# A change to a kernel

A Trainium2 kernel in raw Bass. Each change is traced through the code before it is run; then its result is given, and at the end why.

## The inputs

The reference program's inputs, by name, type and shape:

~~~text
x: float32 [2048, 512]
src: int32 [67584]
dst: int32 [67584]
edge_attr_16: float32 [67584, 16]
edge_weight: float32 [67584]
L0_gnn_Wq: float32 [512, 512]
L0_gnn_bq: float32 [512]
L0_gnn_Wk: float32 [512, 512]
L0_gnn_bk: float32 [512]
L0_gnn_Wv: float32 [512, 512]
L0_gnn_bv: float32 [512]
L0_gnn_Wo: float32 [512, 512]
L0_gnn_bo: float32 [512]
L0_gnn_We: float32 [16, 8]
L0_gnn_be: float32 [8]
L1_gnn_W1: float32 [512, 512]
L1_gnn_b1: float32 [512]
L1_gnn_W2: float32 [512, 512]
L1_gnn_b2: float32 [512]
L1_gnn_W3: float32 [512, 512]
L1_gnn_b3: float32 [512]
L2_gnn_W: float32 [512, 512]
L2_gnn_b: float32 [512]
L3_gnn_weight: float32 [512, 512]
~~~

## The kernel

This version passes the check below. Parts that the changes do not touch are left out, as marked.

~~~python
import math
from contextlib import ExitStack
import numpy as np
import concourse.bass as bass
from concourse import mybir
from concourse.alu_op_type import AluOpType as ALU
F32, F32R, BF16, F16 = mybir.dt.float32, mybir.dt.float32r, mybir.dt.bfloat16, mybir.dt.float16
I32, U32 = mybir.dt.int32, mybir.dt.uint32
ACT = mybir.ActivationFunctionType
AX = mybir.AxisListType
P = 128
N = 2048
# ... lines 13 to 18 left out
NT = N // P
KT = D // P
# ... lines 21 to 24 left out
GPC = NGRAPH // GROUPS
# ... lines 26 to 30 left out
BATCH = HGRAPH
NBATCH = P // BATCH
# ... lines 33 to 61 left out
def prep_memory(nc, keep, m):
# ... lines 63 to 108 left out
    m.cnt, m.ones, m.end, m.first = (small[0:NGRAPH, i * GN:(i + 1) * GN] for i in range(4))
# ... lines 110 to 119 left out
PREP_SEMS = ("in_columns indexed in_wq in_wk scaled h_first in_part3 in_src in_dst in_next in_w in_we in_be out_rec next_filled iota ident_made consts own_edge diag fields hot hist "
             "turn turned bias_mm bias_sum cnt binned low row base viol viol_row flag_row flag_all span span_row first "
             "most most_row most_one most_all mask graph_of starts_mm padded var std pool dve "
             + " ".join(f"in_attr{i}" for i in range(5)) + " " + " ".join(f"in_x{i}" for i in range(4)))
def prep_sp(nc, io, keep, m, s):
    sp = nc.sync
# ... lines 126 to 131 left out
    with nc.allow_non_contiguous_dma(reason="the first of each partition's edges"):
# ... lines 133 to 135 left out
    for i in range(4):
        sp.dma_start(m.x_all[:, 4 * i:4 * i + 4], x_view[:, 4 * i:4 * i + 4, :]).then_inc(s[f"in_x{i}"], 16)
    sp.wait_ge(s["padded"], 1)
    sp.dma_start(io["rec_dram"][E:E + WHALF, :].rearrange("e f -> (e f)").unsqueeze(0), m.pad[:]).then_inc(s["out_rec"], 16)
    for t in range(2):
        sp.dma_start(keep.h[:, t], x_view[:, t, :]).then_inc(keep.first[f"in_x{t}"], 16)
# ... lines 142 to 202 left out
        pool.iota(keep.d0[rows], pattern=[[1, CPT], [2 * GN, HGRAPH]], base=half * GN, channel_multiplier=0, **exact).then_inc(s["pool"], 1)
        pool.wait_ge(s["pool"], 9 + 3 * half)
        pool.iota(keep.iota_cnt[rows], pattern=[[1, CCOLS]], base=-half * NT, channel_multiplier=0, **exact).then_inc(s["pool"], 1)
# ... lines 206 to 214 left out
def prep_act(nc, io, keep, m, s):
# ... lines 216 to 223 left out
    for k in range(TGROUPS):
# ... lines 225 to 229 left out
        if k == TGROUPS // 2:
            act.wait_ge(s["hist"], HSTEPS)
            act.dma_start(keep.build.wq_raw, weight_view(io["L0_gnn_Wq"])).then_inc(s["in_wq"], 16)
    for i, tiles in enumerate((slice(0, PER), slice(PER, NT))):
        act.wait_ge(s["var"], i + 1)
        act.sqrt(keep.rstd[:, tiles], keep.rstd[:, tiles]).then_inc(s["std"], 1)
        if i == 0:
            build_act(nc, io, keep, keep.build, keep.first, True, "early")
def prep_pe(nc, io, keep, m, s):
# ... lines 239 to 291 left out
    pe.wait_ge(s["first"], 1)
    pe.wait_ge(s["graph_of"], 1)
    for z in range(2):
        mm = pe.matmul(m.start_ps[:, z], m.graph_of[:, z], m.first, start=True, stop=True)
# ... lines 296 to 302 left out
    build_pe(nc, io, keep, keep.build, keep.first, True, "turns")
# ... lines 304 to 307 left out
def prep_dve(nc, io, keep, m, s):
# ... lines 309 to 338 left out
    def norm_part(i):
        dve.wait_ge(s[f"in_x{i}"], 16)
# ... lines 341 to 406 left out
    dve.scalar_tensor_tensor(m.first, m.end, -1.0, m.cnt, ALU.add, ALU.subtract).then_inc(s["first"], 1)
# ... lines 408 to 434 left out
    settle(largest(8))
    dve.tensor_reduce(m.most[:, 0:1], m.group_max, axis=AX.X, op=ALU.max).then_inc(s["most"], 1)
    norm(0)
    for i in range(1, 4):
        op = norm_part(i)
        if i == 1:
            dve.wait_ge(s["most_row"], 1)
            dve.tensor_reduce(m.most_one, m.most_row, axis=AX.X, op=ALU.max).then_inc(s["most_one"], 1)
    variances(1, op)
    dve.wait_ge(s["most_all"], 1)
    settle(dve.tensor_copy(m.most_all, m.most_ps))
    settle(dve.tensor_scalar(m.exponent, m.most_all.bitcast(I32), 23, None, ALU.logical_shift_right))
    settle(dve.tensor_scalar(m.exponent, m.exponent, 16, None, ALU.max))
    up, down = keep.scale[:, 0:2].bitcast(I32), keep.scale[:, 2:4].bitcast(I32)
    dve.tensor_scalar(up, m.exponent, -1, 268, ALU.mult, ALU.add)
    settle(dve.tensor_scalar(down, m.exponent, -14, None, ALU.add))
    dve.tensor_scalar(keep.scale[:].bitcast(I32), keep.scale[:].bitcast(I32), 23, None, ALU.logical_shift_left)
    norm(1)
def edge_prep(nc, io, keep):
    s, m = keep.prep, Space()
    prep_memory(nc, keep, m)
    assert m.used <= AT_H
    prep_sp(nc, io, keep, m, s)
    prep_pool(nc, io, keep, m, s)
    prep_act(nc, io, keep, m, s)
    prep_pe(nc, io, keep, m, s)
    prep_dve(nc, io, keep, m, s)
CW = 3 * CCOLS
HP = 2 * H
SLABS = NT // 2
SCOLS = 2 * P
WORK = 3
STAGES = 4
def chunk_place(m, c):
    if c < LAST - 2:
        return m.w_new[:, c % 2]
    return m.stage[:, c % 2 * 2:c % 2 * 2 + 2].rearrange("p b n -> p (b n)")
def chunk_mark(c, first_round):
    if first_round and c >= LAST - 4:
        late = c - (LAST - 4)
        if late % 2 == 1:
            return "new_late", late // 2 + 1
        return "new", LAST - 4 + late // 2 + 1
    return "new", c + 1
def build_memory(nc, keep, m):
    place = placer(nc, keep)
    hots = keep.x[:].rearrange("p t d -> p (t d)").bitcast(F16)
    n_src, n_eb, n_cw, n_tile = (2 * BATCH * c for c in (P, NT * HP, CW, 2 * NT))
    m.eb_parts = place("eb_parts", [P, 2, P, HP], F16, AT_EB)
    m.w_slab = place("w_slab", [P, 2, 4, BATCH * CCOLS], F32, AT_SLAB)
    m.fields = place("fields", [P, FIELDS, P], F32, AT_REST + 5632)
    m.h_t = place("h0_t", [P, 2, KT, SCOLS], F16, AT_REST + 11264)
    m.keys = place("keys", [P, 2, 2, P, 2], BF16, AT_REST + 15360)
    m.ints = place("ints", [P, 3, P], I32, AT_REST + 17408)
    m.w_parts = place("w_parts", [P, 2, P, 2, 2], F16, AT_REST + 18944)
    m.w_spare = place("w_spare", [P, D], F32, AT_REST + 20992)
    m.w_new = place("w_new", [P, 2, 512], F32, AT_REST + 23552)
    m.stage = place("stage", [P, STAGES, SCOLS], F32, AT_REST + 27648)
    m.hot_src = hots[:, 0:n_src].rearrange("p (z g c) -> p z g c", z=2, g=BATCH)
    m.hot_eb = hots[:, n_src:n_src + n_eb].rearrange("p (z g c) -> p z g c", z=2, g=BATCH)
    m.hot_cw = hots[:, n_src + n_eb:n_src + n_eb + n_cw].rearrange("p (z g c) -> p z g c", z=2, g=BATCH)
    m.hot_tile = hots[:, n_src + n_eb + n_cw:n_src + n_eb + n_cw + n_tile].rearrange("p (z g t two) -> p z g t two", z=2, g=BATCH, two=2)
    m.h_slab = keep.h[:].rearrange("p b d -> p (b d)").bitcast(F16).rearrange("p (z k n) -> p z k n", z=2, k=KT), m.h_t[:]
# ... lines 498 to 504 stand in the diff
    m.work_ps, m.bias_ps = keep.banks[:, 0:WORK], keep.banks[:, 7]
    m.cw_ps = keep.banks[:, WORK:7].rearrange("p b (g c) -> p (b g) c", c=P)
    m.deg_ps = m.cw_ps[0:2 * GTILES, 0:GROUPS, CW:P]
BUILD_SEMS = "got read turned copied keyed parts hots batch bias_done slab added biased chunk new dve store0 store1"
FIRST_SEMS = "new_late"
LATER_SEMS = "indexed old0 old1"
PROJECT_SEMS = "in_x0 in_x1 relued h_turned h_copied h_low out_h in_h0 in_h1 proj projected "
PROJECT_SEMS += "w_squared w_total w_read w_high w_low in_part0 in_part1 in_part2 " + " ".join(
    f"out_p{i}" for i in range(STAGES))
LAST = GTILES * NBATCH
# ... lines 515 to 536 stand in the diff
def projections(first_round):
    pieces = {n: [] for n in range(LAST)}
    if not first_round:
        return pieces
    number, n = 0, SLAB_START
    def add(place, slab, parts):
        nonlocal number
        for c in parts:
            pieces[place].append(("q" if c < KT else "k", number, slab, c % KT))
            number += 1
    pieces["turns"], pieces["early"], pieces["start"] = [("h", 0), ("h", 1)], [], []
    add("early", 0, (0, 1))
    add("start", 0, (2, 3, 4, 5))
    pieces["start"].append(("total", 0))
    add(1, 0, (6, 7))
    pieces[1] += [("h", 2), ("h", 3)]
# ... lines 553 to 566 stand in the diff
        for _ in range(min(VALUES_OF_BATCH[n % NBATCH], 2 * NT - j)):
            pieces[n].append(("v", number, j // 2, j % 2))
            number += 1
            j += 1
        n += 1
    assert n < LAST
    return pieces
def work_slots(first_round):
    marks, uses = [], {}
    def use(key, mark):
        n = len(marks)
        uses[key] = n % WORK, marks[n - WORK] if n >= WORK else None
        marks.append(mark)
    pieces = projections(first_round)
    def use_pieces(place):
        for piece in pieces[place]:
            if piece[0] == "h":
                use(piece, ("h_copied" if piece[1] < 2 else "h_low", piece[1] + 1))
            elif piece[0] == "total":
                use(piece, ("w_read", 2 * piece[1] + 1))
            else:
                use(piece, ("projected", piece[1] + 1))
    if first_round:
        use_pieces("turns")
        use_pieces("early")
    for f in range(FGROUPS):
        use(("fields", 0, f), ("turned", f + 1))
    if first_round:
        use_pieces("start")
    for n in range(LAST):
        t, i = divmod(n, NBATCH)
        use_pieces(n)
        if n >= 4:
            use(("chunk", n - 4), chunk_mark(n - 4, first_round))
        if t + 1 < GTILES and i == 3:
            for f in range(FGROUPS):
                use(("fields", t + 1, f), ("turned", FGROUPS * (t + 1) + f + 1))
    for c in range(LAST - 4, LAST):
        use(("chunk", c), chunk_mark(c, first_round))
    return uses
def build_pool(nc, io, keep, m, s, first_round):
    pool = nc.gpsimd
    records = io["rec_dram"].rearrange("e f -> (e f)").unsqueeze(1)
    if not first_round:
        pool.wait_ge(s["indexed"], 1)
    for t in range(1 if first_round else 0, GTILES):
        if t > 0:
            pool.wait_ge(s["read"], FGROUPS * t)
        if first_round and t == 1:
            clear_prep(pool, keep, s)
        for z in range(2):
            pool.indirect_dma_start(keep.gathered[:, z, :], None, records,
                                    bass.IndirectOffsetOnAxis(ap=keep.idx[:, 2 * t + z:2 * t + z + 1], axis=0)).then_inc(s["got"], 16)
def clear_prep(pool, keep, s):
    pool.wait_ge(s["turned"], FGROUPS)
    pool.wait_ge(s["hots"], 1)
    pool.wait_ge(s["out_h"], 16)
    pool.wait_ge(s["w_high"], KT)
    nums = sorted(x.num for x in keep.prep.values())
    assert nums == list(range(nums[0], nums[0] + len(nums)))
    pool.sem_clear(range(nums[0], nums[-1] + 1))
EARLY = 2 * BATCH
def unit_parts(t, first_round):
# ... lines 630 to 632 left out
def build_dve(nc, io, keep, m, s, first_round):
# ... lines 634 to 654 left out
    def residual(t, piece=0):
# ... lines 656 to 668 left out
    def first_low():
        dve.wait_ge(keep.prep["h_first"], 1)
# ... lines 671 to 693 left out
    def weight_low(j):
        dve.wait_ge(s["w_high"], j + 1)
        which = j // KT
        dve.scalar_tensor_tensor(part_of(keep, j, 1), part_place(m, j), keep.w_powers[:, which:which + 1], part_of(keep, j, 0),
                                 ALU.mult, ALU.subtract).then_inc(s["w_low"], 1)
    def hots(n, turned=()):
        t, i = divmod(n, NBATCH)
# ... lines 701 to 729 left out
        dve.tensor_tensor(m.hot_eb[:, z].rearrange("p g (t c) -> p g t c", t=NT), values, tiles, ALU.mult).then_inc(s["hots"], 1)
    def evacuate(n):
        if not first_round:
            out = keep.bias[:].rearrange("p (h t) m -> p t h m", h=H)[:, :, :, n]
            dve.wait_ge(s["bias_done"], n + 1)
            dve.tensor_tensor(out, m.bias_ps[:, 0:NT * H].rearrange("p (t h) -> p t h", h=H), out, ALU.add).then_inc(s["biased"], 1)
        if n % NBATCH == 0:
            dve.wait_ge(s["slab"], n + 1)
            part = CPT // GROUPS
            op = dve.tensor_tensor(keep.deg[:].rearrange("q b (g c) -> q b g c", c=part), m.deg_ps.rearrange("q g (c b) -> q b g c", c=part),
                                   keep.deg[:].rearrange("q b (g c) -> q b g c", c=part), ALU.add)
            if first_round:
                op.then_inc(s["added"], 1)
        if not first_round:
            dve.wait_ge(s["slab"], n + 1)
            for c in range(GROUPS):
                to_count = keep.count[:, :, c, n].rearrange("p s (b h) -> p b h s", h=2)
                sums = m.cw_ps[:, 4 * c:4 * c + 4, 0:CCOLS].rearrange("p b (h s) -> p b h s", h=2)
                op = dve.tensor_tensor(to_count, sums, to_count, ALU.add)
            op.then_inc(s["added"], 1)
    def copy_late(c):
        bank, _ = uses["chunk", c]
        dve.wait_ge(s["chunk"], c + 1)
        if c < LAST - 2:
            dve.wait_ge(s[f"store{c % 2}"], 16 * (c // 2))
        else:
            for i in range(STAGES):
                dve.wait_ge(s[f"out_p{i}"], 16 * (4 * NT + 2 * NT) // STAGES)
        dve.tensor_scalar(chunk_place(m, c), m.work_ps[:, bank], keep.scale[:, 3:4], None, ALU.mult).then_inc(s["new_late"], 1)
    def add_weights(c):
        bank, _ = uses["chunk", c]
        dve.wait_ge(s["chunk"], c + 1)
        dve.wait_ge(s[f"old{c % 2}"], 16 * (c // 2 + 1))
        if c >= 2:
            dve.wait_ge(s[f"store{c % 2}"], 16 * (c // 2))
        dve.scalar_tensor_tensor(m.w_new[:, c % 2], m.work_ps[:, bank], keep.scale[:, 3:4], m.w_old[:, c % 2],
                                 ALU.mult, ALU.add).then_inc(s["new"], 1)
    if not first_round:
        dve.tensor_scalar(keep.idx_f[:], keep.starts[:], float(E), float(FIELDS), ALU.min, ALU.mult).then_inc(s["dve"], 1)
        k += 1
        dve.wait_ge(s["dve"], k)
        dve.tensor_copy(keep.idx[:], keep.idx_f[:]).then_inc(s["indexed"], 1)
        dve.tensor_scalar(keep.starts[:], keep.starts[:], float(WHALF), None, ALU.add)
    pieces = projections(first_round)
    prep_keys(0)
    residual(0)
    hots(0)
    if first_round:
        first_low()
    for n in range(LAST):
        t, i = divmod(n, NBATCH)
        if n + 1 < LAST:
            hots(n + 1, [piece[1] for piece in pieces[n] if piece[0] == "h" and n > 1])
        if first_round and n == 0:
            weight_powers(0)
            residual(0, 1)
        if first_round and n == SECOND_TOTAL:
            weight_powers(1)
        if t + 1 < GTILES:
            if i == 4:
                prep_keys(t + 1)
            if i == 5:
                residual(t + 1)
# ... lines 793 to 805 stand in the diff
            add_weights(c)
        elif c % 2 == 1:
            copy_late(c)
def build_act(nc, io, keep, m, s, first_round, stage=None):
    act = nc.scalar
    uses, pieces = work_slots(first_round), projections(first_round)
    scale = float(HD) ** -0.5
    def copy_fields(t):
        for f in range(FGROUPS):
            bank, _ = uses["fields", t, f]
            n = min(4, FIELDS - 4 * f)
            act.wait_ge(s["read"], FGROUPS * t + f + 1)
            if t:
                act.wait_ge(s["parts"], part_count(t - 1, 0, first_round) if t > 1 else len(unit_parts(0, first_round)))
            act.copy(m.fields[:, 4 * f:4 * f + n, :],
                     m.work_ps[:, bank, 0:n * P].rearrange("p (f g) -> p f g", f=n)).then_inc(s["turned"], 1)
    def copy_part(t, piece=0):
        z, units = t % 2, unit_parts(t, first_round)[piece]
        weight = m.fields[:, 2, units].unsqueeze(2).to_broadcast([P, units.stop - units.start, 2])
        biases = m.fields[:, 3:FIELDS, units].rearrange("p h u -> p u h")
        act.wait_ge(s["turned"], FGROUPS * (t + 1))
        if t >= 2:
            act.wait_ge(s["hots"], NBATCH * (t - 1))
        act.activation(m.w_parts[:, z, units, 0], weight, ACT.Copy, scale=keep.scale[:, 1:2])
        act.activation(m.eb_parts[:, z, units, 0:H], biases, ACT.Copy, scale=keep.scale[:, 0:1]).then_inc(s["copied"], 1)
    def copy_weights(c):
        bank, _ = uses["chunk", c]
        act.wait_ge(s["chunk"], c + 1)
        if 2 <= c < LAST - 2:
            act.wait_ge(s[f"store{c % 2}"], 16 * (c // 2))
# ... lines 836 to 843 stand in the diff
            act.wait_ge(s["bias_done"], n + 1)
            act.copy(keep.bias[:].rearrange("p (h t) m -> p t h m", h=H)[:, :, :, n],
                     m.bias_ps[:, 0:NT * H].rearrange("p (t h) -> p t h", h=H)).then_inc(s["biased"], 1)
        act.wait_ge(s["batch"], n + 1)
        if first_round:
            to_count = keep.count[:, :, :, n].rearrange("p s c (b h) -> p s c b h", h=2)
            act.copy(to_count, m.cw_ps[:, :, 0:CCOLS].rearrange("p (c b) (h s) -> p s c b h", c=GROUPS, h=2))
# ... lines 851 to 856 stand in the diff
        act.wait_ge(s[f"in_x{t % 2}"], 16 * (t // 2 + 1))
        act.activation(keep.h[:, t % 2], keep.h[:, t % 2], ACT.Relu, bias=keep.shift[:, t:t + 1],
                       scale=keep.rstd[:, t:t + 1]).then_inc(s["relued"], 1)
    def copy_turned(t):
        bank, _ = uses["h", t]
        act.wait_ge(s["h_turned"], t + 1)
        if t >= 2:
            act.wait_ge(s["out_h"], 16 * (t // 2))
        out = m.h_first[:] if t < 2 else m.h_t[:, 0]
        act.copy(out[:, :, t % 2 * P:(t % 2 + 1) * P], m.work_ps[:, bank].rearrange("p (k n) -> p k n", k=KT)).then_inc(s["h_copied"], 1)
    def square(which):
        act.wait_ge(keep.prep[("in_wq", "in_wk")[which]], 16)
# ... lines 869 to 875 stand in the diff
            act.wait_ge(s["w_read"], 4 if j == 2 * KT else 2)
# ... lines 877 to 883 stand in the diff
            last = max(piece[1] for n in range(LAST) for piece in pieces[n] if piece[0] == "q")
            act.wait_ge(s["proj"], last + 1)
        which = j // KT
        act.activation(part_of(keep, j, 0), part_place(m, j), ACT.Copy, scale=keep.w_powers[:, which:which + 1]).then_inc(s["w_high"], 1)
    def copy_projected(piece):
        kind, w, at, c = piece
        bank, _ = uses[piece]
        out, result = m.stage[:, w % STAGES], m.work_ps[:, bank, 0:SCOLS]
        whole = kind != "v" and at == 0
        act.wait_ge(s["proj"], w + 1)
        if w >= STAGES:
            act.wait_ge(s[f"out_p{w % STAGES}"], 16 * (w // STAGES))
        if kind == "q":
            act.activation(out, result, ACT.Identity, bias=keep.bq_col[:, c:c + 1],
                           scale=scale / H_SCALE if whole else keep.w_undo[:, 0:1]).then_inc(s["projected"], 1)
        elif kind == "k":
            act.activation(out, result, ACT.Identity, bias=keep.bk_col[:, c:c + 1],
                           scale=1.0 / H_SCALE if whole else keep.w_undo[:, 1:2]).then_inc(s["projected"], 1)
        else:
            act.activation(out, result, ACT.Copy, scale=keep.w_undo[:, 2:3]).then_inc(s["projected"], 1)
    if stage == "early":
        act.wait_ge(keep.prep["in_columns"], 48)
        act.mul(keep.bq_col[:], keep.bq_col[:], scale).then_inc(keep.prep["scaled"], 1)
        act.wait_ge(keep.prep["scaled"], 1)
        act.wait_ge(keep.normed, 1)
        relu(0)
        relu(1)
        copy_turned(0)
        copy_turned(1)
        square(0)
        for piece in pieces["early"]:
            copy_projected(piece)
        return
    copy_fields(0)
    if first_round:
        act.wait_ge(keep.normed, 2)
    for piece in range(len(unit_parts(0, first_round))):
        copy_part(0, piece)
    if first_round:
        for i, piece in enumerate(pieces["start"][:KT]):
            copy_projected(piece)
            if i == 1:
                act.copy(m.h_t[:, 0], m.h_first[:]).then_inc(keep.prep["h_first"], 1)
                square(1)
        relu(2)
        relu(3)
    for n in range(LAST):
        t, i = divmod(n, NBATCH)
        for piece in pieces[n]:
            if piece[0] == "h":
                copy_turned(piece[1])
            elif piece[0] != "total":
                copy_projected(piece)
        if first_round and n == 1:
            for j in range(KT):
                weight_high(j)
        copy_sums(n)
        if first_round and n in SQUARES:
            square_quarter(SQUARES[n])
# ... lines 943 to 949 stand in the diff
                copy_fields(t + 1)
                copy_part(t + 1)
        if n + 1 < LAST:
            for piece in pieces[n + 1]:
                if piece[0] == "h" and n > 0:
                    relu(piece[1])
    if first_round:
        for c in range(LAST - 4, LAST, 2):
            copy_weights(c)
def build_pe(nc, io, keep, m, s, first_round, stage=None):
    pe = nc.tensor
    uses, pieces = work_slots(first_round), projections(first_round)
    def turn_fields(t):
        if first_round and t == 0:
            pe.wait_ge(keep.got, 32)
        else:
            pe.wait_ge(s["got"], 32 * (t if first_round else t + 1))
        view = keep.gathered[:].rearrange("p z (e f) -> p f (z e)", f=FIELDS)
        for f in range(FGROUPS):
            bank, free = uses["fields", t, f]
            if free:
                pe.wait_ge(s[free[0]], free[1])
            n = min(4, FIELDS - 4 * f)
            for i in range(n):
                mm = pe.transpose(m.work_ps[:, bank, i * P:(i + 1) * P], view[:, 4 * f + i], keep.ident[:])
            mm.then_inc(s["read"], 1)
    def turn_weights(c):
        q = c // 4
        bank, free = uses["chunk", c]
        if free:
            pe.wait_ge(s[free[0]], free[1])
        if c % 4 == 0:
            pe.wait_ge(s["slab"], 4 * q + 4)
        tiles = m.w_slab[:, q % 2].rearrange("p c (u s) -> p s (c u)", s=NT)
        for i in range(4):
            mm = pe.transpose(m.work_ps[:, bank, i * P:(i + 1) * P], tiles[:, c % 4 * 4 + i], keep.ident[:])
        mm.then_inc(s["chunk"], 1)
    def turn_h(t):
        bank, free = uses["h", t]
        if free:
            pe.wait_ge(s[free[0]], free[1])
        pe.wait_ge(s["relued"], t + 1)
        for k in range(KT):
            mm = pe.transpose(m.work_ps[:, bank, k * P:(k + 1) * P], keep.h[:, t % 2, k * P:(k + 1) * P], keep.ident[:])
        mm.then_inc(s["h_turned"], 1)
    def project(piece):
        kind, w, at, c = piece
        bank, free = uses[piece]
        if free:
            pe.wait_ge(s[free[0]], free[1])
        out, cols = m.work_ps[:, bank, 0:SCOLS], slice(c * P, (c + 1) * P)
        passes = [(0, k, 0) for k in range(KT)] + [(1, k, 0) for k in range(KT)] + [(0, k, 1) for k in range(KT)]
        if kind == "v":
            slab, tile = divmod(at, 2)
            if at % 2 == 0 and c == 0:
                pe.wait_ge(s[f"in_h{slab % 2}"], 16 * (slab // 2 + 1))
            if at == 0 and c == 0:
                pe.wait_ge(s["w_low"], 3 * KT)
            for n, (zw, k, zh) in enumerate(passes):
                mm = pe.matmul(out, m.h_slab[slab % 2][:, zh, k, tile * P:(tile + 1) * P], keep.wq[:, zw, k, c * SCOLS:(c + 1) * SCOLS],
                               start=n == 0, stop=n == len(passes) - 1)
        elif at == 0:
            if c == 0 and kind == "q":
                pe.wait_ge(keep.prep["in_wq"], 16)
                pe.wait_ge(s["h_copied"], 2)
            if c == 0 and kind == "k":
                pe.wait_ge(keep.prep["in_wk"], 16)
            for k in range(KT):
                mm = pe.matmul(out, (m.wq_raw if kind == "q" else m.wk_raw)[:, k, cols], m.h_first[:, k, :], start=k == 0, stop=k == KT - 1)
        else:
            if c == 0 and kind == "q":
                pe.wait_ge(s["h_low"], 2 * at + 2)
            if at == 1 and c == 0:
                pe.wait_ge(s["w_low"], KT if kind == "q" else 2 * KT)
# ... lines 1024 to 1026 left out
        mm.then_inc(s["proj"], 1)
# ... lines 1028 to 1037 left out
    def added(n):
        return n // NBATCH + 1 if first_round else n + 1
    if stage == "turns":
        for piece in pieces["turns"]:
            turn_h(piece[1])
        return
    if first_round:
        for piece in pieces["early"]:
            project(piece)
    turn_fields(0)
    if first_round:
        for piece in pieces["start"][:KT]:
            project(piece)
        total(pieces["start"][KT])
    for n in range(LAST):
        t, i = divmod(n, NBATCH)
        z = n % 2
        for piece in pieces[n]:
            if piece[0] == "h":
                turn_h(piece[1])
            elif piece[0] == "total":
                total(piece)
            else:
                project(piece)
        pe.wait_ge(s["hots"], n + 1)
        if n:
            pe.wait_ge(s["biased"], n)
        for g in range(BATCH):
            parts = m.hot_eb[:, z, g].rearrange("p (t two h) -> p two t h", two=2, h=H)
            for part in range(2):
                mm = pe.matmul(m.bias_ps[:, 0:NT * H], m.hot_src[:, z, g], parts[:, part], start=g == part == 0,
                               stop=g == BATCH - 1 and part == 1)
        mm.then_inc(s["bias_done"], 1)
        if n:
            pe.wait_ge(s["slab"], n)
            pe.wait_ge(s["added"], added(n - 1))
        if i == 0:
            pe.matmul(m.deg_ps, keep.half_of[:, GTILES - 1 - t:3 * GTILES - 1 - t], keep.match[:], start=True, stop=True)
        for g in range(BATCH):
            pe.matmul(m.cw_ps[:, g, 0:2 * CCOLS], m.hot_src[:, z, g], m.hot_cw[:, z, g, 0:2 * CCOLS], start=True, stop=False)
            mm = pe.matmul(m.cw_ps[:, g, CCOLS:2 * CCOLS], m.hot_src[:, z, g], m.hot_cw[:, z, g, 2 * CCOLS:CW], start=False, stop=True)
        mm.then_inc(s["batch"], 1)
        if n >= 4:
            turn_weights(n - 4)
        if t + 1 < GTILES and i == 3:
            turn_fields(t + 1)
    for c in range(LAST - 4, LAST):
        turn_weights(c)
def build_sp(nc, io, keep, m, s, first_round):
    sp = nc.sync
    pieces = projections(first_round)
    x_view = io["x"].rearrange("(t p) d -> p t d", p=P)
    def load_old(c):
        sp.dma_start(m.w_old[:, c % 2], io["weight_dram"][c // 4, :, c % 4 * 512:(c % 4 + 1) * 512]).then_inc(s[f"old{c % 2}"], 16)
    def store_chunk(c):
        sp.wait_ge(s[chunk_mark(c, first_round)[0]], chunk_mark(c, first_round)[1])
        if not first_round and c + 2 < LAST:
            load_old(c + 2)
        place = chunk_place(m, c) if first_round else m.w_new[:, c % 2]
        sp.dma_start(io["weight_dram"][c // 4, :, c % 4 * 512:(c % 4 + 1) * 512], place).then_inc(s[f"store{c % 2}"], 16)
    def load_x(t):
        if t >= 2:
            sp.wait_ge(s["h_turned"], t - 1)
# ... lines 1101 to 1107 stand in the diff
        sp.wait_ge(s["projected"], w + 1)
        if kind == "v":
            place = io["v_dram"][at * P:(at + 1) * P, c * SCOLS:(c + 1) * SCOLS]
        else:
# ... lines 1112 to 1125 stand in the diff
    if first_round:
        sp.wait_ge(keep.got, 32)
        sp.dma_start(m.wk_raw, weight_view(io["L0_gnn_Wk"])).then_inc(keep.prep["in_wk"], 16)
        for piece in pieces["early"]:
            store_piece(piece)
        load_x(2)
        load_x(3)
        for j in range(KT):
            load_part(j)
        for piece in pieces["start"][:2]:
            store_piece(piece)
        sp.wait_ge(s["h_low"], 2)
        sp.dma_start(io["h_dram"][0], m.h_t[:]).then_inc(s["out_h"], 16)
        for piece in pieces["start"][2:KT]:
            store_piece(piece)
    else:
        load_old(0)
        load_old(1)
    for n in range(LAST):
        for piece in pieces[n]:
            if piece[0] == "h":
                t = piece[1]
                if t % 2 == 1:
                    sp.wait_ge(s["h_low"], t + 1)
                    sp.dma_start(io["h_dram"][t // 2], m.h_t[:]).then_inc(s["out_h"], 16)
# ... lines 1151 to 1160 stand in the diff
                        sp.wait_ge(s[f"out_p{i}"], 16 * (2 * KT // STAGES))
                    sp.dma_start(keep.qk_first, io["qk_dram"][0]).then_inc(keep.attention_sems["in_qk0"], 16)
                if piece[0] == "v" and piece[2] % 2 == 1 and piece[3] == 1 and piece[2] // 2 + 2 < SLABS:
                    load_h(piece[2] // 2 + 2)
                if piece[0] == "v" and piece[2] == NT - 1 and piece[3] == 1:
                    sp.dma_start(keep.wo[:], weight_view(io["L0_gnn_Wo"])).then_inc(keep.attention_sems["in_wo"], 16)
                if piece[0] == "v" and piece[2] == NT - 3 and piece[3] == 1:
                    for i in range(STAGES):
                        sp.wait_ge(s[f"out_p{i}"], 16 * ((2 * KT * SLABS + 4) // STAGES))
                    sp.dma_start(keep.h[:], io["v_dram"][0:2 * P, :].rearrange("(j p) d -> p j d", p=P)).then_inc(keep.attention_sems["in_v0"], 16)
        if first_round and n == LAST - 1:
            sp.wait_ge(s["hots"], LAST)
            load_second_keys(nc, io, keep, keep.attention_sems["in_qk1"])
# ... lines 1174 to 1181 stand in the diff
        store_chunk(c)
    if not first_round:
        await_stores(sp, s)
def load_second_keys(nc, io, keep, landed):
    nc.sync.dma_start(keep.qk_second, io["qk_dram"][1]).then_inc(landed, 16)
def await_stores(sp, s):
    for z in range(2):
        sp.wait_ge(s[f"store{z}"], 16 * (LAST // 2))
def build_round(nc, io, keep, m, s, first_round):
    build_sp(nc, io, keep, m, s, first_round)
    build_pool(nc, io, keep, m, s, first_round)
    build_act(nc, io, keep, m, s, first_round)
    build_pe(nc, io, keep, m, s, first_round)
    build_dve(nc, io, keep, m, s, first_round)
def build_matrices(nc, io, keep):
    pool, sp = nc.gpsimd, nc.sync
    m, first, later = keep.build, keep.first, keep.later
    for engine in (nc.sync, nc.gpsimd, nc.scalar, nc.tensor, nc.vector):
        engine.wait_ge(keep.counted, 1)
    rounds = nc.values_load(keep.rounds[0:1, :], min_val=1, max_val=ROUNDS_MAX)
    build_round(nc, io, keep, m, first, True)
    nums = sorted(later[n].num for n in later)
    assert nums == list(range(nums[0], nums[0] + len(nums)))
    with nc.If(rounds > 1):
        await_stores(sp, first)
        sp.wait_ge(keep.attention_sems["in_qk1"], 16)
        nc.all_engine_barrier()
        with nc.Fori(1, rounds):
            build_round(nc, io, keep, m, later, False)
            nc.all_engine_barrier()
            pool.dma_reset(range(nums[0], nums[-1] + 1))
            pool.sem_clear(range(nums[0], nums[-1] + 1))
            nc.all_engine_barrier()
        load_second_keys(nc, io, keep, keep.again)
        sp.wait_ge(keep.again, 16)
        nc.all_engine_barrier()
def attention_memory(nc, keep, m):
    place = placer(nc, keep)
    m.qk = keep.qk_first, keep.qk_second
    m.v = keep.h[:], place("v", [P, 2, D], F32, AT_REST + 15360)[:]
    m.prob = place("prob", [P, 4, D + GN], F32, AT_REST)
    m.stats = place("stats1", [P, 8 * NT], F32, AT_REST + 9216)
    m.row_max, m.row_sum = (place(name, [P, 2, H], F32, AT_REST + 9728 + 64 * i) for i, name in enumerate(("row_max", "row_sum")))
    m.prob_t = place("prob_t", [P, 2, D], F32, AT_REST + 11264)
    m.bo_row = place("bo_row", [P, D], F32, AT_REST + 20992)
    m.att_t = place("att_t", [P, KT, P], F32, AT_REST + 23552)
    m.moments = m.stats[:, 6 * NT:8 * NT].rearrange("p (t two) -> p t two", two=2)
    m.wo_ps, m.av_ps, m.pt_ps = (keep.banks[:, 2 * i:2 * i + 2] for i in range(3))
    m.s_ps = keep.banks[:, 6:8].rearrange("p o (j n) -> p o j n", j=2)
ATTENTION_SEMS = ("in_wo in_bo plus wo score score_read lowered exped prob turned copied_prob weighed copied_av wo_done var std normed dve "
                  "in_qk0 in_qk1 in_v0 in_v1 out_deg in_deg deg deg_root dis own_dis dis_made dis_rowed " + " ".join(f"in_x{i}" for i in range(SLABS)) + " " + " ".join(f"out_x{i}" for i in range(4)))
SHORT = NT - 3
FIRST = -4
def attention_periods():
    return range(FIRST, NT + 1)
def is_tile(t):
    return 0 <= t < NT
def attention_sp(nc, io, keep, layers, m, s, ls):
    sp = nc.sync
    x_view = io["x"].rearrange("(t p) d -> p t d", p=P)
    v_view = io["v_dram"].rearrange("(t p) d -> p t d", p=P)
    def load_qk(slab):
        sp.dma_start(m.qk[slab % 2], io["qk_dram"][slab]).then_inc(s[f"in_qk{slab % 2}"], 16)
    def load_v(slab):
        sp.dma_start(m.v[slab % 2], v_view[:, 2 * slab:2 * slab + 2]).then_inc(s[f"in_v{slab % 2}"], 16)
    def load_x(slab):
        sp.dma_start(keep.x[:, 2 * slab:2 * slab + 2, :], x_view[:, 2 * slab:2 * slab + 2, :]).then_inc(s[f"in_x{slab}"], 16)
    sp.wait_ge(keep.first["batch"], LAST)
    load_x(0)
    sp.wait_ge(keep.first["slab"], LAST)
# ... lines 1252 to 1254 left out
    for t in attention_periods():
        slab, odd = divmod(t + 4, 2)
        if odd and slab + 2 < SLABS:
# ... lines 1258 to 1266 left out
        if t == 1:
            sp.wait_ge(keep.first["biased"], LAST)
            await_stores(sp, keep.first)
# ... lines 1270 to 1275 left out
        if t == 5:
            sp.wait_ge(keep.first["chunk"], LAST)
            sp.dma_start(layers.w_raw[:], weight_view(io[LAYERS[0]])).then_inc(ls["in_w"], 16)
        slab, odd = divmod(t + 1, 2)
        if is_tile(t + 1) and odd and slab + 2 < SLABS:
# ... lines 1281 to 1284 left out
def attention_pool(nc, io, keep, m, s):
    pool = nc.gpsimd
    pool.wait_ge(s["in_bo"], 16)
    for t in range(NT):
        pool.wait_ge(s[f"in_x{t // 2}"], 16)
        pool.wait_ge(s["prob"], t + 1)
        pool.tensor_tensor(keep.x[:, t, :], keep.x[:, t, :], m.bo_row[:], ALU.add).then_inc(s["plus"], 1)
def attention_act(nc, io, keep, layers, m, s, tools):
# ... lines 1293 to 1302 left out
    def copy_mixed(t):
# ... lines 1304 to 1306 left out
        else:
            act.wait_ge(keep.first["store0"], 16 * (LAST // 2))
# ... lines 1309 to 1344 left out
def attention_pe(nc, io, keep, m, s, tools):
    pe = nc.tensor
    def scores(t):
        slab, j = divmod(t, 2)
# ... lines 1349 to 1353 left out
        else:
            pe.wait_ge(keep.first["slab"], LAST)
            pe.wait_ge(keep.first["biased"], LAST)
# ... lines 1357 to 1373 left out
        slab, j = divmod(t, 2)
# ... lines 1375 to 1579 left out
LAYER_SEMS = ("looped in_w in_b in_all whi wlo wturned relued turned copied hi lo prod ghi glo agg fin "
              "relu_h plus relued_sum var std normed out_sum out_root dis2 paired dis2_row dis2_t own dve phi part part_done y "
              "relued_y yfin peak peak_row peak_one peak_all w_scaled h_scaled g_scaled b_scaled e_scaled odis1u odis2 unscaled y_scaled var_last std_last normed_last "
              + " ".join(f"in_x{i} out_x{i}" for i in range(PER)) + " " + " ".join(f"in_raw{i}" for i in range(RAWS)))
# ... lines 1584 to 1588 left out
def layers_sp(nc, io, keep, m, s, attended):
    sp = nc.sync
# ... lines 1591 to 1593 left out
    def load_own(c, b):
        sp.dma_start(m.tiles[:, b], x_own[c, b]).then_inc(s[f"in_x{b}"], 16)
# ... lines 1596 to 1602 left out
    await_stores(sp, keep.first)
# ... lines 1604 to 1649 left out
def layers_pool(nc, m, s, attended):
# ... lines 1651 to 1662 left out
    for t in range(NT):
        b = t % PER
        pool.wait_ge(s[f"in_x{b}"], 16 * (t // PER + 1))
        pool.tensor_tensor(m.tiles[:, b], m.tiles[:, b], m.b3_row[:], ALU.add).then_inc(s["plus"], 1)
def act_tools(nc, keep, m, s):
# ... lines 1668 to 1679 left out
    def relu(norm, t):
# ... lines 1681 to 1685 left out
        elif norm == 2 and t >= NT - PER:
# ... lines 1687 to 1706 left out
    def split_hi(layer, t):
# ... lines 1708 to 1710 left out
        elif layer < 3:
            act.wait_ge(s["h_scaled"], (layer - 1) * GROUPS + c + 1)
        elif layer == 3:
# ... lines 1714 to 1726 left out
def layers_act(nc, keep, m, s, tools):
# ... lines 1728 to 1825 left out
    def part_hi(n):
        half, q = divmod(n, NT)
        act.wait_ge(s[f"in_raw{n % RAWS}"], 16 * (n // RAWS + 1))
        if n >= 3:
            name, value = part_mark(n - 3)
            act.wait_ge(s[name], value)
# ... lines 1832 to 1850 left out
def split_views(m, layer, t, part):
    out, cols = m.h_parts[:, t % 2, part], m.h_t[:, :, t * P:(t + 1) * P]
    if layer == 3:
        first = 2 * t % GPC
        cols = m.h_t[:].rearrange("p k (c v g) -> p k c g v", c=GROUPS, g=GPC)[:, :, t // PER, first:first + 2]
        out = out.rearrange("p k (z v) -> p k z v", z=2)
    return out, cols
def pe_tools(nc, keep, m, s):
    pe = nc.tensor
    peaks = 0
    def turn(norm, t):
# ... lines 1862 to 1867 left out
        elif norm or t >= 2:
# ... lines 1869 to 1883 left out
def layers_pe(nc, keep, m, s, tools):
# ... lines 1885 to 1896 left out
    def await_parts(layer, t):
# ... lines 1898 to 1901 left out
        elif layer:
# ... lines 1903 to 1980 left out
    def between(layer, c, n):
# ... lines 1982 to 1997 left out
        elif layer < 2:
# ... lines 1999 to 2120 left out
def layers_dve(nc, keep, m, s, tools):
# ... lines 2122 to 2162 left out
    def add_loop(t):
        first = 2 * t % GPC
        diag = keep.count[:, t, t // PER].rearrange("p v g -> p g v")[:, first:first + 2]
        dve.tensor_tensor(diag, diag, keep.ident[:].rearrange("p (g v) -> p g v", g=2), ALU.add).then_inc(s["looped"], 1)
    def products(layer):
        late = slots(layer) - 1
        for t in range(NT + late):
# ... lines 2170 to 2172 left out
            elif t < NT and t >= 2 and (layer == 3 or t > 3):
                split_lo(layer, t)
            elif t == 2:
# ... lines 2176 to 2191 left out
    def finish(layer, c):
        for b in range(PER):
# ... lines 2194 to 2208 left out
            if layer == 3:
                dve.wait_ge(s["relued_sum"], t + 1)
                dve.wait_ge(s[f"in_x{b}"], 16 * (GROUPS + c + 1))
# ... lines 2212 to 2309 left out
def late_semaphores(nc, keep):
    attention, layers = ATTENTION_SEMS.split(), LAYER_SEMS.split()
    cleared, later = list(keep.prep.values()), list(keep.later.values())
# ... lines 2313 to 2315 left out
    table.update(semaphores(nc, "gcn", " ".join(layers[len(over):])))
# ... lines 2317 to 2332 left out
INPUTS = ("x", "src", "dst", "edge_attr_16", "edge_weight", "L0_gnn_Wq", "L0_gnn_bq", "L0_gnn_Wk", "L0_gnn_bk",
          "L0_gnn_Wv", "L0_gnn_bv", "L0_gnn_Wo", "L0_gnn_bo", "L0_gnn_We", "L0_gnn_be", "L1_gnn_W1", "L1_gnn_b1",
          "L1_gnn_W2", "L1_gnn_b2", "L1_gnn_W3", "L1_gnn_b3", "L2_gnn_W", "L2_gnn_b", "L3_gnn_weight")
def program(nc, io):
    io = dict(io)
# ... lines 2338 to 2341 left out
    io["h_dram"] = nc.dram_tensor("h_dram", [SLABS, P, 2, KT, SCOLS], F16, kind="Internal").ap()
    io["qk_dram"] = nc.dram_tensor("qk_dram", [SLABS, P, 2, KT, SCOLS], F32, kind="Internal").ap()
    io["v_dram"] = nc.dram_tensor("v_dram", [N, D], F32, kind="Internal").ap()
    keep, layers, tools = Space(), Space(), Space()
    with ExitStack() as mem:
        sb = lambda *a: mem.enter_context(nc.sbuf_tensor(*a))
        keep.ident = sb("ident", [P, P], F32)
        keep.starts = sb("starts", [P, GTILES * 2], F32)
        keep.rounds = sb("rounds", [P, 1], I32)
        keep.rstd = sb("rstd0", [P, NT], F32)
        keep.shift = sb("shift0", [P, NT], F32)
        keep.dis1 = sb("dis1", [P, NT], F32)
        keep.scale = sb("scale", [P, 4], F32)
        keep.odis1 = sb("odis1", [P, NT], F32)
        keep.own_mask = sb("own_mask", [P, GN], F32)
        keep.d0 = sb("d0", [P, P], F32)
        keep.iota_src = sb("iota_src", [P, P], F16)
        keep.iota_tile = sb("iota_tile", [P, NT, 2], F16)
        keep.iota_cnt = sb("iota_cnt", [P, CCOLS], F16)
        keep.half_of = sb("half_of", [P, 3 * GTILES - 1], F16)
        keep.match = sb("match", [P, P], F16)
        keep.deg = sb("deg", [2 * GTILES, HGRAPH, CPT], F32)
        keep.idx_f = sb("idx_f", [P, GTILES * 2], F32)
        keep.idx = sb("idx", [P, GTILES * 2], U32)
        keep.bq_col, keep.bk_col = sb("bq_col", [P, KT], F32), sb("bk_col", [P, KT], F32)
        keep.bv_col = sb("bv_col", [P, KT], F32)
        w_small = sb("w_small", [P, 16], F32)
        keep.w_squares, keep.one = w_small[:, 0:2 + KT], w_small[:, 15:16]
        keep.w_powers, keep.w_undo = w_small[:, 6:12], w_small[:, 12:15]
        layers_smalls(mem, nc, layers)
        keep.count = sb("count", [P, NT, GROUPS, GN, GPC], F16)
        keep.banks = mem.enter_context(nc.psum_tensor("banks", [P, 8, 512], F32))
        keep.shared = -(-nc.sbuf_base // 64) * 64
        place = placer(nc, keep)
        keep.x = place("x_sb", [P, NT, D], F32, AT_X)
        keep.bias = place("bias", [P, H * NT, GN], F32, AT_BIAS)
        keep.wk = place("wk_sb", [P, 2, KT, D], F16, AT_K)
        keep.wq = place("wq_sb", [P, 2, KT, D], F16, AT_Q)
        keep.wo = place("wo_sb", [P, KT, D], F32, AT_Q)
        keep.qk_first = place("qk_first", [P, 2, KT, SCOLS], F32, AT_K)[:]
        keep.qk_second = place("qk_second", [P, 2, KT, SCOLS], F32, AT_EB)[:]
        keep.h = place("h0", [P, 2, D], F32, AT_H)
        keep.gathered = place("gathered", [P, 2, WHALF * FIELDS], F32, AT_REST)
        layers_memory(nc, keep, layers)
        keep.got, keep.again = (nc.alloc_semaphore(n) for n in ("got", "again"))
        keep.counted, keep.normed = (nc.alloc_semaphore(n) for n in ("counted", "normed"))
        keep.prep = semaphores(nc, "prep", PREP_SEMS)
        keep.first = semaphores(nc, "first", f"{BUILD_SEMS} {FIRST_SEMS} {PROJECT_SEMS}")
        keep.later = semaphores(nc, "later", f"{BUILD_SEMS} {LATER_SEMS}")
        keep.attention_sems, signals = late_semaphores(nc, keep)
        keep.build = Space()
# ... lines 2393 to 2402 left out
    arrays, io = {}, {}
# ... lines 2404 to 2406 left out
        io[name] = nc.dram_tensor(f"in_{name}", a.shape, mybir.dt.from_np(a.dtype), kind="ExternalInput").ap()
# ... lines 2408 to 2411 left out
~~~

## The check

Each version is built for the chip and then run in the instruction-level simulator with its race detector on. The run must end, and the outputs must be finite and agree with the reference within bounds. A version can fail by a data race, a semaphore race, a deadlock, NaN or inf, wrong values, a read of memory that it has not written, or a refusal by the build. The simulator fills memory that was never written with NaN and refuses most reads of bytes that still belong to an earlier tile.

## Change 1, to the kernel above

~~~diff
--- before.py
+++ after.py
@@ -498,7 +498,7 @@
     m.w_old = m.h_t[:].rearrange("p z k n -> p (z k n)").bitcast(F32).rearrange("p (z c) -> p z c", z=2)
     free = keep.count[:].rearrange("p s c v g -> p (s c v g)").bitcast(F32)[:, NT * D:]
     m.wq_raw = free[:, 0:KT * D].rearrange("p (k d) -> p k d", k=KT)
-    m.wk_raw = m.w_slab[:, 1]
+    m.wk_raw, m.x_pair = m.w_slab[:, 1], keep.h
     m.h_first = place("h_first", [P, KT, SCOLS], F32, AT_K)
     m.w_beside = place("w_beside", [P, D], F32, AT_K + 4096)
     m.unread = hots[:, 0:KT * D].rearrange("p (k d) -> p k d", k=KT)
@@ -515,22 +515,31 @@
 FGROUPS = 3
 PIECES_OF_BATCH = (2, 1, 2, 1, 2, 2, 2, 1)
 VALUES_OF_BATCH = (1, 1, 2, 1, 1, 2, 2, 2)
-SLAB_START = 2
+SLAB_START = 3
 V_START = 41
-SPLITS = {2: (4,), 3: (5,), 4: (6,), 5: (7,)}
-SPLITS.update({V_START - KT + k: (2 * KT + k,) for k in range(KT)})
+HIGHS = {1: range(KT, 2 * KT), 36: (2 * KT,), 37: (2 * KT + 1, 2 * KT + 2), 39: (2 * KT + 3,)}
+LOWS = {1: range(KT), 2: (KT, KT + 1), 3: (KT + 2, KT + 3), 37: (2 * KT,), 38: (2 * KT + 1, 2 * KT + 2), 40: (2 * KT + 3,)}
+SECOND_SLAB = (1, 1, 1, 1, 2, 2)
 SQUARES = {10 + k: k for k in range(KT)}
 SECOND_TOTAL = 16
 def part_place(m, j):
-    if j in (0, 1, 4, 5):
-        return m.w_new[:, j % 4]
-    return m.w_beside[:] if j == 3 else m.w_spare[:]
+    if j < 2:
+        return m.w_new[:, j]
+    if j == KT - 1:
+        return m.w_beside[:]
+    if KT <= j < 2 * KT:
+        return m.wk_raw[:, j - KT]
+    return m.x_pair[:, j - 2 * KT - 1] if 2 * KT < j < 3 * KT - 1 else m.w_spare[:]
 def part_landed(keep, j):
-    if j in (0, 1, 4, 5):
-        return keep.first[f"in_part{j % 4}"], 16 * (j // 4 + 1)
-    if j == 3:
+    if j < 2:
+        return keep.first[f"in_part{j}"], 16
+    if j == KT - 1:
         return keep.prep["in_part3"], 16
-    return keep.first["in_part2"], 16 * ({2: 1, 6: 2, 7: 3}[j] if j < 2 * KT else 3 + KT + j - 2 * KT + 1)
+    if KT <= j < 2 * KT:
+        return keep.prep["in_wk"], 16
+    if 2 * KT < j < 3 * KT - 1:
+        return keep.first[f"in_x{j - 2 * KT - 1}"], 16 * (NT // 2 + 1)
+    return keep.first["in_part2"], 16 * (1 if j == 2 else 2 + KT if j == 2 * KT else 3 + KT)
 def part_of(keep, j, part):
     weights = keep.wk if j // KT == 1 else keep.wq
     return weights[:, part, j % KT]
@@ -553,14 +562,14 @@
     for slab in range(1, SLABS):
         c = 0
         while c < 2 * KT:
-            take = range(c, min(c + (PIECES_OF_BATCH[n % NBATCH] if n > 5 else 1), 2 * KT))
+            take = range(c, min(c + (SECOND_SLAB[n - SLAB_START] if slab == 1 else PIECES_OF_BATCH[n % NBATCH]), 2 * KT))
             add(n, slab, take)
             c = take.stop
             n += 1
         if slab + 1 < SLABS:
             pieces[n - 1] += [("h", 2 * slab + 2), ("h", 2 * slab + 3)]
-    assert n <= V_START
-    assert not any(piece[0] == "q" for b in range(V_START - KT, V_START) for piece in pieces[b])
+    assert n <= min(b for b in LOWS if 2 * KT + 1 in LOWS[b]) + 1
+    assert not any(piece[0] == "q" for b in range(min(b for b in HIGHS if 2 * KT in HIGHS[b]) + 1, V_START) for piece in pieces[b])
     pieces[SECOND_TOTAL].append(("total", 1))
     j, n = 0, V_START
     while j < 2 * NT:
@@ -793,13 +802,11 @@
         if not first_round and n >= 4:
             add_weights(n - 4)
         evacuate(n)
-        if first_round and n == 0:
+        if first_round and n == 1:
             h_low(2)
             h_low(3)
-            for j in range(KT):
-                weight_low(j)
         if first_round:
-            for j in SPLITS.get(n, ()):
+            for j in LOWS.get(n, ()):
                 weight_low(j)
     for c in range(LAST - 4, LAST):
         if not first_round:
@@ -836,8 +843,8 @@
         if c >= LAST - 2:
             for i in range(STAGES):
                 act.wait_ge(s[f"out_p{i}"], 16 * (4 * NT + 2 * NT) // STAGES)
-        if c < 2:
-            act.wait_ge(s["w_low"], KT + 1 + c)
+        if c == 0:
+            act.wait_ge(s["w_low"], KT)
         act.activation(chunk_place(m, c), m.work_ps[:, bank], ACT.Copy, scale=keep.scale[:, 3:4]).then_inc(s["new"], 1)
     def copy_sums(n):
         if first_round:
@@ -851,6 +858,8 @@
         q = n // 4
         if n % 4 == 0 and q >= 2:
             act.wait_ge(s["chunk"], 4 * (q - 1))
+        if first_round and n == 4:
+            act.wait_ge(s["w_low"], 2 * KT)
         slab = m.w_slab[:, q % 2, n % 4].rearrange("p (b c) -> p b c", b=BATCH)
         act.copy(slab, m.cw_ps[:, :, CCOLS:2 * CCOLS]).then_inc(s["slab"], 1)
     def relu(t):
@@ -869,7 +878,7 @@
         out, source = (m.unread, m.wq_raw) if which == 0 else (m.w_slab[:, 0], m.wk_raw)
         act.activation(out, source, ACT.Square, accum_out=keep.w_squares[:, which:which + 1]).then_inc(s["w_squared"], 1)
     def square_quarter(k):
-        act.wait_ge(s["in_part2"], 16 * (4 + k))
+        act.wait_ge(s["in_part2"], 16 * (2 + k))
         act.activation(m.w_spare[:], m.w_spare[:], ACT.Square, accum_out=keep.w_squares[:, 2 + k:3 + k]).then_inc(s["w_squared"], 1)
     def weight_high(j):
         if j % KT == 0:
@@ -877,7 +886,6 @@
         if j == KT:
             act.wait_ge(s["proj"], 2 * KT)
             act.wait_ge(s["h_low"], 2)
-            act.wait_ge(s["w_low"], KT)
         landed, value = part_landed(keep, j)
         act.wait_ge(landed, value)
         if j == 2 * KT:
@@ -943,7 +951,7 @@
         if first_round and n >= 4:
             copy_weights(n - 4)
         if first_round:
-            for j in SPLITS.get(n, ()):
+            for j in HIGHS.get(n, ()):
                 weight_high(j)
         if t + 1 < GTILES:
             if i == 3:
@@ -1101,7 +1109,10 @@
         sp.dma_start(keep.h[:, t % 2], x_view[:, t, :]).then_inc(s[f"in_x{t % 2}"], 16)
     def load_h(slab):
         sp.wait_ge(s["out_h"], 16 * SLABS)
-        sp.wait_ge(s["proj"], 2 * KT * SLABS + 4 * max(slab - 1, 0))
+        if slab == 0:
+            sp.wait_ge(s["w_low"], 3 * KT - 1)
+        else:
+            sp.wait_ge(s["proj"], 2 * KT * SLABS + 4 * (slab - 1))
         sp.dma_start(m.h_slab[slab % 2], io["h_dram"][slab]).then_inc(s[f"in_h{slab % 2}"], 16)
     def store_piece(piece):
         kind, w, at, c = piece
@@ -1112,14 +1123,14 @@
             place = io["qk_dram"][at, :, 0 if kind == "q" else 1, c]
         sp.dma_start(place, m.stage[:, w % STAGES]).then_inc(s[f"out_p{w % STAGES}"], 16)
     def load_part(j):
-        w = io[("L0_gnn_Wq", "L0_gnn_Wk", "L0_gnn_Wv")[j // KT]]
+        w = io["L0_gnn_Wv" if j >= 2 * KT else "L0_gnn_Wq"]
         if j == 2 * KT:
             sp.wait_ge(s["w_squared"], 2 + KT)
-        elif j >= KT:
-            sp.wait_ge(s["w_low"], j if j > KT + 2 else j - KT + 1)
+        elif j == 3 * KT - 1:
+            sp.wait_ge(s["w_low"], 2 * KT + 1)
         sp.dma_start(part_place(m, j), w[j % KT * P:(j % KT + 1) * P, :]).then_inc(part_landed(keep, j)[0], 16)
     def load_quarter(k):
-        sp.wait_ge(s["w_low"], 2 * KT)
+        sp.wait_ge(s["w_low"], KT)
         if k:
             sp.wait_ge(s["w_squared"], 2 + k)
         sp.dma_start(m.w_spare[:], io["L0_gnn_Wv"][k * P:(k + 1) * P, :]).then_inc(s["in_part2"], 16)
@@ -1151,10 +1162,12 @@
                     if t + 1 < NT:
                         load_x(t + 1)
                         load_x(t + 2)
+                    else:
+                        for j in range(2 * KT, 3 * KT - 1):
+                            load_part(j)
             elif piece[0] != "total":
                 store_piece(piece)
                 if piece[0] == "k" and piece[2:] == (SLABS - 1, KT - 1):
-                    load_h(0)
                     load_h(1)
                 if piece[0] == "v" and piece[2:] == (5, 1):
                     for i in range(STAGES):
@@ -1174,8 +1187,10 @@
         if n in range(4, LAST):
             store_chunk(n - 4)
         if first_round:
-            for j in SPLITS.get(n + 1, ()):
-                load_part(j)
+            if 2 * KT in LOWS.get(n, ()):
+                load_part(3 * KT - 1)
+            if 3 * KT - 2 in LOWS.get(n, ()):
+                load_h(0)
             if n + 1 in SQUARES:
                 load_quarter(SQUARES[n + 1])
     for c in range(LAST - 4, LAST):
~~~

### Trace

1. The hunks, in order.
 - `m.x_pair = keep.h`: a second name for the [P, 2, D] tile buffer.
 - Schedule tables: `SLAB_START` 3, with `HIGHS`, `LOWS` and `SECOND_SLAB` replacing `SPLITS`.
 - `part_place`/`part_landed`: parts 4 to 7 become `m.wk_raw`, with landing mark `keep.prep["in_wk"]`. Parts 9 and 10 use `x_pair` with `in_x0`/`in_x1`; parts 8 and 11 use `w_spare`.
 - `projections`: piece counts and asserts.
 - `build_dve`: `h_low(2)`, `h_low(3)` and lows 0 to 3 move from n=0 to the end of n=1.
 - `copy_weights`: the `w_low` wait becomes KT at c=0. `copy_sums`: new wait `w_low` 2*KT at n=4.
 - `square_quarter`: `in_part2` counts become 2+k. `weight_high`: the `w_low` wait goes, and its calls follow `HIGHS`.
 - `build_sp`: `load_h(0)`, `load_part` and `load_quarter` get new waits and places.

2. Schedule asserts. KT is 4, as the four w_squared quarters and the `PIECES_OF_BATCH` use show, and NBATCH is 8 (eight entries).
 Slab 1 takes n=3..8 as 1,1,1,1,2,2. Slab 2 takes 9..13, slab 3 14..18, slab 4 19..23, slab 5 24..28, slab 6 29..33. Slab 7 takes 34 (2), 35 (1), 36 (2), 37 (2), 38 (1), so n ends at 39.
 The first assert asks n <= 38+1, which holds. Slab 7's q pieces are c0,c1 at 34, c2 at 35, c3 at 36. The second assert covers 37..40 and holds.

3. Is there a slot cycle from moving `h_low(3)` to DVE n=1? The use list runs h0,h1, two early, three fields, four start, total (index 11), pieces 6,7 (12,13), h2,h3 (14,15), then slab 1 c0 at n=3 (16) and fields of tile 1 (17..19).
 Index 17 waits for `h_low` 3 and index 18 for `h_low` 4, both at PE n=3. DVE reaches them at the end of n=1, before `hots(3)`. DVE needs `h_copied` 4, which ACT gives at the start of n=1 from PE's n=1 transposes. Nothing in that chain needs `hots` above 2. No cycle here.

4. Lows 0 to 3 at DVE n=1 wait for `w_high` 4. ACT issues `weight_high(0..3)` at n=1 before `copy_sums(1)`, so they are available.
 Lows 4,5 at n=2 write `wk` part 1, whose first 2048 bytes are `w_beside` (AT_K + 4096). The readers of `w_beside` are `weight_high(3)`, covered by the `w_high` 5 wait, and `weight_low(3)`, earlier in the DVE queue and covered by the `s["dve"]` wait in `hots(3)`, which stands between. `weight_high(4..7)` writes part 0, the bytes of `h_first`, after `act.wait_ge(s["proj"], 2 * KT)` and `h_low` 2. So the removed `w_low` wait was not needed for those bytes.

5. What does `weight_high(4)` wait for? `landed, value = part_landed(keep, j)` now gives `keep.prep["in_wk"], 16` for j = 4..7. This is a semaphore of the prep set, not of `keep.first`. Who clears the prep set, and when?
 `clear_prep` runs on the Pool queue at t == 1. It waits for `read` 3, then `turned` 3, `hots` 1, `out_h` 16, and last `pool.wait_ge(s["w_high"], KT)`, that is 4. It then does `pool.sem_clear(range(nums[0], nums[-1] + 1))` over every `keep.prep` number, and "in_wk" stands in `PREP_SEMS`.

6. Where do the new waits lie against `w_high` 4? On ACT at n=1: pieces 6,7, `copy_turned(2)`, `copy_turned(3)`, then `weight_high(0..3)`, bringing `w_high` to 4. Then `copy_sums(1)`, with `act.wait_ge(s["batch"], n + 1)` for 2. Only then does `HIGHS.get(1)` give `weight_high(4)` with its wait for in_wk >= 16.
 `w_high` reaches 4 before that wait on ACT's own queue. No semaphore that Pool waits for is raised after it: `w_high` 5 to 8 would be, but Pool waits only for 4. Before the change, the last prep landing mark was `in_part3` at j=3, inside `w_high` 4; parts 4 to 7 used `keep.first` marks.

7. Does something hold Pool back? `read` and `turned` 3 come from fields of tile 0, before the loop. `hots` 1 is DVE's first. `out_h` 16 is already required by `copy_turned(2)`. So Pool is parked on `w_high` when `weight_high(3)` completes, and the clear follows at once.
 Could ACT reach the in_wk wait sooner by running ahead of its engine? It must pass `batch` 2. PE at n=1 does pieces 6,7, two tile turns, 32 bias matmuls, then 32 or so count matmuls before `batch`. ACT's four `weight_high` need only the `w_low`-free marks and `w_read` 2, and start once `h_turned` 4 is in, while PE still has all the bias and count matmuls to do. So `weight_high(3)` most likely completes while PE is still in that batch, and the clear lands before ACT gets past `batch` 2.

8. What follows? in_wk is 0 after the clear, and its one increment in the build, the `m.wk_raw` load, is spent. ACT waits for 16 for ever. `weight_high(4)` never runs, so DVE stops in `weight_low(4)` at n=2 on `w_high` 5, and PE and SP stop behind them. Re-use of cleared numbers by the attention set, in `late_semaphores`, is left out in part; those increments would come from queues behind the stalled build.
 On the other order, clear after wait, the values would be right but the clear would still be unordered with the wait: a semaphore race.

9. Remaining places, briefly.
 `copy_sums` at n=4 writes `w_slab[:, 1]`, the bytes of `wk_raw`, and waits for `w_low` 8, raised at DVE n=3: closed. `copy_weights(0)` overwrites `w_new[:, 0]` after `w_low` 4, which covers parts 0 and 1.
 `in_part2` counts: part 2 is 1, quarters 2 to 5, part 8 is 6 = 2+KT, part 11 is 7 = 3+KT. They agree.
 Parts 9 and 10 load into `keep.h` after SP's wait for `h_low` 16, so tiles 14 and 15 are turned. `in_x0` and `in_x1` reach 16*9 = 16*(NT // 2 + 1).
 `load_quarter(0)` after `w_low` 4 frees `w_spare` from part 2. `load_part(11)` at SP n=37 waits for `w_low` 9, the last read of part 8. `load_h(0)` at n=38 waits for `w_low` 11, after parts 9 and 10 are read. PE's v pieces at 41 wait for `w_low` 12, given at DVE n=40.

10. Weighing. Buffers, counts and the schedule close. One fault stands: `part_landed` makes ACT wait on prep's `in_wk` after `w_high` 4, the very mark that lets Pool clear that set. The likely order puts the clear first by the length of PE's remaining batch work, and the run then stops with ACT waiting for 16 on a zeroed semaphore. A detector naming the unordered clear would instead report a semaphore race. The forecast is a hang, with the semaphore race next.

Verdict before the run: it deadlocks (chance of passing: 5 in 100).

### Result

The version failed with a semaphore race.

~~~text
SemaphoreRace: Pool (I-1167) clears semaphore 107:prep_in_wk from 16 to 0 and is not ordered after Activation (I-1281)'s wait for it >= 16, which this update can make false again: on hardware the wait may pass before that, after it, or never.
~~~

## Trying a fix

Steps 5, 6 and 8 found it: Pool's clear of `prep_in_wk` (107) from 16 to 0 waits for `w_high` 4 only, before Activation's wait. Parts 5 to 7 repeat that wait, so the clear must follow `w_high` 8, not 5.

~~~diff
--- before.py
+++ after.py
@@ -631,5 +631,5 @@
     pool.wait_ge(s["hots"], 1)
     pool.wait_ge(s["out_h"], 16)
-    pool.wait_ge(s["w_high"], KT)
+    pool.wait_ge(s["w_high"], 2 * KT)
     nums = sorted(x.num for x in keep.prep.values())
     assert nums == list(range(nums[0], nums[0] + len(nums)))
~~~

`w_high` 8 is raised behind all four `in_wk` waits on ACT's queue, so the clear is ordered after them. The new risk is a cycle: Pool's tile 1 gather now waits for `weight_high(7)`. That needs `batch` 2 and `proj` 8, both given at n=1, while PE first needs the gather at n=3. No cycle appears. A second fault in the late V parts or the moved buffers could still show. Chance of passing: 85 in 100.

The patched version passed the check.

The run confirms that a clear held until `w_high` 8 passes the check; the patched version was not run on a chip. The patch cures the fault: 8 is the first count raised behind all four waits. The gather of tile 1 stands behind the clear on Pool's queue, so it too now waits for `weight_high(7)`. `part_landed` is another place: parts 4 to 7 could wait for `w_squared` 2, a `keep.first` mark that `square(1)` raises behind its own `in_wk` wait (not run).

## Why change 1 failed

Rule, from the message: a clear that can make a wait false again must be ordered after that wait, here after the last of those for parts 4 to 7. The kernel before the change kept it, since those parts waited on `keep.first` marks, outside the cleared set.

A chip would be exposed: the message says the wait may never pass. An ACT stopped there would stall the build (not run).

The trace in hindsight. Steps 5 and 6 found the real pair of lines; steps 7, 8 and 10 turned it into the wrong forecast. Step 7 assumed "the clear lands before ACT gets past `batch` 2" from PE's remaining matmuls. That is a timing estimate: no printed wait holds ACT's wait back until after the clear.

Step 8 then reserved the semaphore race for "the other order". The ordering is missing on every schedule, while the hang needs the clear to come first. The check's list already names a semaphore race as a failure, and step 8 itself gave that name to a clear unordered with the wait, so it had to be weighed beside the hang.

The schedule counts of steps 2 and 3 and the `in_part2` counts of step 9 recount correctly. The trace named no second fault, and the patched version showed none.

To carry over. When a change makes an engine wait on a semaphore of a set that another engine clears, check that the clear is ordered after the last such wait, directly or through other engines. If it is not, forecast a failure: the unordered clear if the wait passes first, a hang if the clear comes first and nothing raises the semaphore again.
